# A change to a kernel

A Trainium2 kernel in raw Bass. Each change is traced through the code before it is run; then its result is given, and at the end why.

## The inputs

The reference program's inputs, by name, type and shape:

~~~text
x: float32 [128, 128, 128]
adj: float32 [128, 128, 128]
L0_gnn_W: float32 [128, 128]
L0_gnn_b: float32 [128]
L0_ffn_Wr: float32 [128, 8]
L0_ffn_br: float32 [8]
L0_ffn_ln_g: float32 [8, 128]
L0_ffn_ln_b: float32 [8, 128]
L0_ffn_W1: float32 [8, 128, 512]
L0_ffn_b1: float32 [8, 512]
L0_ffn_W2: float32 [8, 512, 128]
L0_ffn_b2: float32 [8, 128]
~~~

## The kernel

This version passes the check below. Parts that the changes do not touch are left out, as marked.

~~~python
import itertools
from contextlib import ExitStack
import concourse.bass as bass
from concourse import mybir
F32, F16, BF16 = mybir.dt.float32, mybir.dt.float16, mybir.dt.bfloat16
I32, U32, U8 = mybir.dt.int32, mybir.dt.uint32, mybir.dt.uint8
ALU = mybir.AluOpType
ACT = mybir.ActivationFunctionType
AX = mybir.AxisListType
P = 128
EPS = 1e-5
TINY = 1.2e-38
WSCALE = 64.0
GPU = 4
ACT_HI = 10
XN = 4
WB = 16
RING_A, RING_B = 6, 12
AHEAD = 9
HINTS, HINTS_LEFT = 6, 12
WEIGHTS_AT = 16512
def ge(eng, sem, count, most=None):
    if isinstance(count, int) and most is not None:
        count = min(count, most)
    if not isinstance(count, int) or count > 0:
        eng.wait_ge(sem, count)
class Time:
    def __init__(self, ring, i, k, active):
        self.ring, self.i, self.k, self.active = ring, i, k, active
    def unit(self, stage):
        m, r = self.i + (self.k - stage) // self.ring, (self.k - stage) % self.ring
        return self.ring * m + r, m, r
def steps(eng, ring, units, last_stage, step, start_round=None):
    def one(i, k, active):
        if k == 0 and start_round:
            start_round(i)
        step(Time(ring, i, k, active))
    def peeled(t):
        one(t // ring, t % ring, [0 <= t - s < units for s in range(last_stage + 1)])
    for t in range(2 * ring):
        peeled(t)
    with eng.Fori(2, units // ring) as i:
        for k in range(ring):
            one(i, k, [True] * (last_stage + 1))
    for t in range(units // ring * ring, units + last_stage):
        peeled(t)
class Weights:
    def __init__(self, eng, table, lists, tensor, stride, moving_from, order):
        self.eng, self.table, self.stride, self.moving_from = eng, table, stride, moving_from
        self.bytes = tensor[:, :, :].rearrange("p e n -> p (e n)").bitcast(U8)
        self.regs = [eng.alloc_register(f"expert{n}") for n in range(4)]
        self.at, self.order, self.left, self.loaded, self.lists = {}, order, 0, 0, lists
    def load(self):
        flat = self.table[:, :, :].rearrange("o t n -> o (t n)")
        self.eng.load(self.regs, flat[0:1, 2 * self.loaded:2 * self.loaded + 4])
        self.loaded += 2
    def values(self, u):
        if u not in self.at:
            for k, reg in enumerate(self.regs):
                self.at.setdefault(u + k // 2, []).append(self.eng.snap(
                    reg, min_val=0, max_val=7 * self.stride, guaranteed_mod_val=0, out_of_modulus=256))
        return self.at[u]
    def ahead(self):
        for u, n, place in itertools.islice(self.order, HINTS):
            last_column = 0 if place >= self.moving_from else 2 * (P - 1)
            self.eng.to_reg(self.values(u)[n] + (WEIGHTS_AT + 2 * place + last_column))
            self.left += 1
    def of(self, u, n, place):
        self.left -= 1
        return self.bytes[:, bass.ds(self.at[u][n] + 2 * place, 2 * P)].bitcast(F16)
    def used(self):
        if self.left <= HINTS_LEFT:
            self.ahead()
        elif self.left == HINTS_LEFT + HINTS // 2 and self.loaded - 2 in self.at and self.loaded < self.lists:
            self.load()
def pick(ap, u):
    return ap[bass.ds(u, 1)].rearrange("o n c d -> (o n) c d")
def gnn_moe(nc, x, adj, gnn_w, gnn_b, wr, br, ln_g, ln_b, w1, b1, w2, b2, out):
    B, N, D = out.shape
    E, _, H = w1.shape
    HJ = H // P
    TOKENS = B * N
    UNITS = B // GPU
    UW = GPU * P
    PAIRS = E * (E - 1) // 2
    TW = P
    LISTS = TOKENS // TW
    EXTRAS = PAIRS - 1
    HEAD, GROUP, BEFORE = 6, 4, 16
    TILES = LISTS + EXTRAS
    ROW = D + 6
    base_of = [sum(E - 1 - n for n in range(a)) for a in range(E)]
    pair_of = [(a, b) for a in range(E) for b in range(a + 1, E)]
    ROUNDS = B // WB
    LW = 104
    FIRST = HEAD
    DVE_HI = WB - ACT_HI
    FAR = 32768.0
    LATE, LATE_TOO = 96, 64
    SCOLS = PAIRS * (B // 8)
    W1H, W1L, W2H, W2L, B2 = 0, H, 2 * H, 3 * H, 4 * H
    WPE = 4 * H + D
    assert N == P and D == P and B == P and H % TW == 0 and LISTS == P and TW == D
    rows = nc.dram_tensor("token_rows", [TOKENS, ROW], F32).ap()
    x_u, adj_u = x, adj
    rows_u = rows.rearrange("(u c n) f -> u n c f", c=GPU, n=P)
    rows_c = rows.rearrange("(c n) f -> n c f", n=P)
# ... lines 108 to 113 left out
    def list_of(u):
        return tiles[u][1] if tiles[u][0] == "main" else None
    def extra_of(u):
        return tiles[u][1] if tiles[u][0] == "extra" else None
    def mixed_of(u):
        return tiles[u - 1][1] if u and tiles[u - 1][0] == "extra" else None
    def experts_of(u):
        if extra_of(u) is None:
            return (None, None)
        a, b = pair_of[extra_of(u)]
        return (a, b) if base_of[a] == extra_of(u) else (b,)
    def places_of(u):
        return len(experts_of(u))
    def is_gated(u):
        return u < HEAD or extra_of(u) is not None or mixed_of(u) is not None
    def is_stored(u):
        return list_of(u) is not None and u >= HEAD
    def gated_until(u):
        return sum(is_gated(v) for v in range(u + 1))
    def twice_until(u):
        return sum(places_of(v) == 2 for v in range(u + 1))
    def stored_until(u):
        return sum(is_stored(v) for v in range(u % RING_B, u + 1, RING_B))
    with ExitStack() as ctx:
        def sb(name, shape, dt=F32, where=ctx):
            return where.enter_context(nc.sbuf_tensor(name, shape, dt))
        def sem(name):
            return ctx.enter_context(nc.semaphore(name))
# ... lines 142 to 147 left out
        before = sb("before", [P, P], F16)
        ones_h = sb("ones_h", [P, P], F16)
# ... lines 150 to 177 left out
        pair_no = sb("pair_no", [P, PAIRS], F16)
        later = sb("later", [P, B], F16)
        low_no = sb("low_no", [P, P], F16)
        graph_before = sb("graph_before", [P, B, PAIRS], F16)
        iota_t = sb("iota_t", [P, 1])
        pair_ab = sb("pair_ab", [P, 2, PAIRS])
        iota_plain = sb("iota_plain", [P, LISTS - HEAD - EXTRAS])
        list_no = sb("list_no", [P, 1])
        head_at = sb("head_at", [P, HEAD])
        a_ends = sb("a_ends", [P, E - 1])
        logits = sb("logits", [P, B, E])
        list_i = sb("list_i", [P, HEAD], I32)
        rest_i = sb("rest_i", [P, EXTRAS + LISTS - HEAD], I32)
        held_at = sb("held_at", [1, HEAD], I32)
        pair_if = sb("pair_if", [P, 2, PAIRS])
        list_hot = sb("list_hot", [P, PAIRS])
        list_pair = sb("list_pair", [P, 2, LISTS])
        same = sb("same", [P, PAIRS])
        ends_list = sb("ends_list", [P, PAIRS])
        valid = sb("valid", [P, PAIRS])
        pe_at = sb("pe_at", [1, LISTS + 1, 2], I32)
        scales = sb("scales", [P, B, 7])
        wide = sb("r_wide", [P, B, E])
        mask = sb("mask", [P, B, E], BF16)
        sm = {n: sb(f"r_{n}", [P, B]) for n in
# ... lines 203 to 208 left out
            x1 = sb("x1", [P, RING_A, GPU, P], where=a)
# ... lines 210 to 227 left out
        q_h = sb("q_h", [P, B], F16)
# ... lines 229 to 246 left out
        order = sb("order", [P, LISTS])
# ... lines 248 to 254 left out
        list_f = sb("list_f", [P, LISTS])
        list_T = sb("list_T", [P, P])
        after = sb("after", [P, PAIRS])
        q_of = sb("q_of", [P, 1])
        ta = sb("ta", [P, 1])
        tb = sb("tb", [P, 1])
        along = sb("along", [P, 3, P], F16)
        with ExitStack() as early:
            from_before = sb("from_before", [P, B, PAIRS], F16, where=early)
            lo_hot = sb("lo_hot", [P, 2, P, WB], F16, where=early)
            hi_step = sb("hi_step", [P, 2, ACT_HI, LISTS + 1], F16, where=early)
            hi_ge = sb("hi_ge", [P, 2, LISTS + 1, DVE_HI], F16, where=early)
        tile_row = sb("tile_row", [P, RING_B, ROW])
# ... lines 268 to 274 left out
        gates = sb("gates", [P, 8, 2])
        onto = sb("onto", [P, 2, D])
        banks = ctx.enter_context(nc.psum_tensor("banks", [P, 8, 512], F32))
        bank = [banks[:, n, :] for n in range(8)]
# ... lines 279 to 283 left out
        wab_st = sem("wab_st")
# ... lines 285 to 304 left out
        held_st, held_ok, zero_ok, mixed_ok, gate_ok, onto_ok = (sem("b_" + n) for n in (
            "held_st", "held", "zero", "mixed", "gate", "onto"))
        lists_T_ps, lists_T_ok, rest_ps, rest_ok = (sem("x_" + n) for n in ("T_ps", "T", "rest_ps", "rest"))
        pair_ok, start_ok, order_ok, extras_ok, whole_ok = (sem("x_" + n) for n in (
            "pair", "start", "order", "extras", "whole"))
        (xn_ok, xT_ps, xh_ok, xl_ok, z_ps, hh_ok, hid_ok, hl_ok, y_ps, part_ok, res_ok) = (sem("b_" + n) for n in (
            "xn", "xT_ps", "xh", "xl", "z_ps", "hh", "hid", "hl", "y_ps", "part", "res"))
        STAT1, XD, GNN, SUM, STAT2, TURN, LOGITS, STORE, SCALED = 0, 1, 2, 3, 5, 4, 5, 6, 7
        SMALL = 8
        LEAN = 10
        W_LOAD, W_STEP = UNITS - 1, UNITS + 2
        W1_BANK, W1_FREED = (0, 1, 2, 3, 2, 3, 0, 1), (0, 0, 0, 0, 3, 4, 1, 2)
        CONSTS, SEEDS = 14, 3
        SLOT_BANK = (4, 5, 6, 7, 0, 1, 2, 3)
        block = ctx.enter_context(nc.Block())
        def rows_left(eng):
            for r in range(RING_A):
                eng.wait_ge(rows_st[r], 16 * ((UNITS - r + RING_A - 1) // RING_A))
        @block.sync
        def _(sp):
            def step(t):
                if t.active[0]:
                    u, m, r = t.unit(0)
                    ge(sp, x1_ok, u - RING_A + 1)
                    sp.dma_start(x_in[:, r], pick(x_u, u)).then_inc(x_ld[r], 16)
                    ge(sp, adjT_ps, u - RING_A + 1)
                    sp.dma_start(adj_in[:, r], pick(adj_u, u)).then_inc(adj_ld[r], 16)
                if t.active[STORE]:
                    u, m, r = t.unit(STORE)
                    ge(sp, x1_ok, u + 1)
                    sp.dma_start(pick(rows_u, u)[:, :, 0:D], x1[:, r]).then_inc(rows_st[r], 16)
                if isinstance(t.i, int) and 0 <= t.unit(0)[0] - W_LOAD < 4:
                    experts_weights(t.unit(0)[0] - W_LOAD)
            w2_rows = w2.rearrange("e (j p) d -> p (e j) d", p=P)
            w2_cols = w2_f[:, :, :].rearrange("p e (j d) -> p (e j) d", j=HJ)
            def experts_weights(n):
                half = slice(n % 2 * (E // 2), (n % 2 + 1) * (E // 2))
                rows_of = slice(half.start * HJ, half.stop * HJ)
                if n < 2:
                    sp.dma_start(w1_f[:, half, :], w1.rearrange("e p h -> p e h")[:, half, :]).then_inc(w1_ld[n], 16)
                else:
                    sp.dma_start(w2_cols[:, rows_of], w2_rows[:, rows_of]).then_inc(w2_ld[n % 2], 16)
            steps(sp, RING_A, UNITS, STORE, step)
            sp.wait_ge(scale_ok, UNITS)
            sp.wait_ge(wab_ok, 1)
            sp.dma_start(rows_c[:, :, D:ROW], scales[:, :, 1:7]).then_inc(wab_st, 16)
            sp.wait_ge(wab_st, 16)
            rows_left(sp)
            sp.wait_ge(held_st, 16 * HEAD)
            for u in range(TILES - RING_B, TILES):
                sp.wait_ge(out_st[u % RING_B], 16 * stored_until(u))
        @block.gpsimd
        def _(pool):
# ... lines 358 to 361 left out
            pool.affine_select(out=ident[:, :], in_=ident[:, :], compare_op=ALU.not_equal, fill=1.0, base=0,
                               pattern=[[-1, P]], channel_multiplier=1).then_inc(ident_ok, 1)
            pool.wait_ge(wr_zero, 2)
            pool.affine_select(out=centre[:, :], in_=centre[:, :], compare_op=ALU.not_equal, fill=1.0 - 1.0 / D, base=0,
                               pattern=[[-1, P]], channel_multiplier=1).then_inc(wr_zero, 1)
            pool.wait_ge(ident_ok, 2)
            pool.affine_select(out=lean[:, :], in_=ident[:, :], compare_op=ALU.not_equal, fill=-1.0, base=1 - P,
# ... lines 369 to 389 left out
            def const(ins):
                ins.then_inc(consts, 1)
            def tables(t):
                if t == SEEDS:
# ... lines 394 to 398 left out
                    pool.affine_select(out=later[:, :], in_=later[:, :], compare_op=ALU.is_gt, fill=0.0,
                                       base=0, pattern=[[1, B]], channel_multiplier=-1).then_inc(filled, 1)
                    pool.memset(ones_tw[:, :], 1.0).then_inc(filled, 1)
                if t == SEEDS + 1:
# ... lines 403 to 412 left out
                    const(pool.affine_select(out=before[:, :], in_=before[:, :], compare_op=ALU.not_equal, fill=-FAR,
                                             base=0, pattern=[[1, P]], channel_multiplier=-1))
                    const(pool.memset(ones_h[:, :], 1.0))
                    small_ones(((pair_no, [[1, PAIRS]], 0, 0), (low_no, [[1, P]], 0, 0)))
                if t == SEEDS + 2:
                    small_ones(((iota_hi, [[1, LISTS + 1]], -1, 0), (number[:, 0:ACT_HI], [[P, ACT_HI]], 1, 1),
                                (number[:, ACT_HI:WB], [[2 * P, DVE_HI]], 2 * P * ACT_HI + 2, 2),
                                (round_base, [[WB * P, ROUNDS]], 0, 0), (iota_t, [[1, 1]], 0, P)))
                if t == SEEDS + 3:
                    last_tables()
            def small_ones(some):
                for ap, pattern, base, per_row in some:
                    const(pool.iota(ap[...], pattern=pattern, base=base, channel_multiplier=per_row,
                                    allow_small_or_imprecise_dtypes=True))
            def last_tables():
                const(pool.iota(pair_ab[:, 1, :], pattern=[[1, PAIRS]], base=1, channel_multiplier=0,
                                allow_small_or_imprecise_dtypes=True))
                for a in range(E - 1):
                    pool.memset(pair_ab[:, 0, base_of[a]:base_of[a + 1]], float(a + 1))
                pool.iota(iota_plain[:, :], pattern=[[1, LISTS - HEAD - EXTRAS]], base=10, channel_multiplier=0,
                          allow_small_or_imprecise_dtypes=True)
                pool.iota(list_no[:, :], pattern=[[1, 1]], base=10 - HEAD, channel_multiplier=1,
                          allow_small_or_imprecise_dtypes=True)
                pool.iota(head_at[:, :], pattern=[[TW, HEAD]], base=0, channel_multiplier=0,
                          allow_small_or_imprecise_dtypes=True)
                pool.memset(same[:, 0:2], 0.0)
                pool.memset(ends_list[:, 0:1], 0.0)
                pool.memset(ends_list[:, PAIRS - 1:PAIRS], 1.0)
                const(pool.memset(pe_at[:, :, :], 0))
                for a in range(E - 1):
                    end = sum(E - 1 - n for n in range(a + 1))
                    last = pool.memset(a_ends[:, a:a + 1], float(end))
                const(last)
            def high_biases():
                pool.wait_ge(small_ld, 16 * SMALL)
                pool.wait_ge(lean_ok, LEAN)
                pool.wait_ge(y_ok, 3)
                pool.tensor_scalar(b1_hl[0:E, :], b1_in[0:E, :], WSCALE, None, ALU.mult).then_inc(b1_ok, 1)
                pool.wait_ge(b1_ok, 1)
                pool.tensor_scalar(b1_hl[32:32 + E, :], b1_in[32:32 + E, :], WSCALE, None, ALU.mult).then_inc(b1_ok, 1)
                pool.wait_ge(b1_ok, 2)
                pool.tensor_scalar(b2_h[32:33], b2_in[32:33], WSCALE, None, ALU.mult).then_inc(b2_ok, 1)
                pool.wait_ge(b2_ok, 1)
                pool.tensor_scalar(wts[0:1, :, B2:WPE], b2_in[0:1], WSCALE, None, ALU.mult).then_inc(b2_ok, 1)
                pool.wait_ge(b2_ok, 2)
# ... lines 458 to 482 left out
            def then(ins):
                made[0] += 1
                ins.then_inc(pool_link, 1)
                pool.wait_ge(pool_link, made[0])
            s = {n: t[:, :] for n, t in sm.items()}
            pool.wait_ge(share_ok, 1)
            then(pool.tensor_tensor(s["w2"], s["e"], s["w1"], ALU.mult))
            pool.tensor_tensor(s["t1"], s["first"], s["w1"], ALU.mult)
            then(pool.tensor_tensor(s["t2"], s["first"], s["w2"], ALU.mult))
            pool.tensor_tensor(s["w1"], s["w1"], s["t1"], ALU.subtract)
            then(pool.tensor_tensor(s["w2"], s["w2"], s["t2"], ALU.subtract))
            pool.tensor_copy(scales[:, :, 5], s["a"])
            pool.tensor_copy(scales[:, :, 6], q_h[:, :])
            pool.tensor_tensor(scales[:, :, 3], s["w2"], s["t1"], ALU.add)
            pool.tensor_tensor(scales[:, :, 4], s["w1"], s["t2"], ALU.add).then_inc(wab_ok, 1)
            pool.wait_ge(mix_ps, E)
            pool.memset(extra[:, 0:D], 0.0).then_inc(zero_ok, 1)
            def fold(ap, count):
                while count > 1:
                    half = count // 2
                    then(pool.tensor_tensor(ap[..., 0:half], ap[..., 0:half], ap[..., count - half:count], ALU.add))
                    count -= half
            def order_of_lists():
# ... lines 506 to 534 left out
                then(pool.tensor_scalar(spare_no[:, 1:], spare_no[:, 1:], rank[:, 0:1], None, ALU.is_equal))
                pool.tensor_tensor(group[:, :, 0], spare_no[:, 1:], mixed_hot[:, 1:], ALU.add).then_inc(order_ok, 1)
            def extras_tables():
                then(pool.tensor_scalar(inside[:, :], start_lo[:, :], 0.0, None, ALU.is_gt))
                then(pool.tensor_tensor(pair_if[:, :, :], pair_ab[:, :, :],
                                        inside[:, :].unsqueeze(1).to_broadcast([P, 2, PAIRS]), ALU.mult))
                pool.tensor_scalar(pair_if[:, :, :], pair_if[:, :, :], -1.0, None, ALU.add)
                then(pool.tensor_tensor(head_hot[:, :, :], list_at[:, :].unsqueeze(1).to_broadcast([P, HEAD, PAIRS]),
                                        head_at[:, :].unsqueeze(2).to_broadcast([P, HEAD, PAIRS]), ALU.subtract))
                then(pool.tensor_scalar(head_hot[:, :, :], head_hot[:, :, :], 0.0, None, ALU.is_equal))
                then(pool.tensor_tensor(head_hot[:, :, :], head_hot[:, :, :],
                                        pair_no[:, :].unsqueeze(1).to_broadcast([P, HEAD, PAIRS]), ALU.mult))
                then(pool.tensor_tensor(head_hot[:, :, :], head_hot[:, :, :],
                                        ends_list[:, :].unsqueeze(1).to_broadcast([P, HEAD, PAIRS]), ALU.mult))
                fold(head_hot, PAIRS)
                pool.tensor_scalar(held_at[:, :], head_hot[0:1, :, 0], float(D), None, ALU.mult).then_inc(extras_ok, 1)
            pool.wait_ge(start_ok, 1)
            pool.wait_ge(consts, CONSTS)
            order_of_lists()
            extras_tables()
            pool.wait_ge(list_ok, 1)
            pool.wait_ge(wab_st, 16)
            rows_left(pool)
            last_token = pool.to_reg(TOKENS - 1)
            def list_at_hand(u):
                if u < HEAD:
                    return list_i[:, u:u + 1].bitcast(U32)
                n = extra_of(u) - 1 if extra_of(u) else EXTRAS + list_of(u) - HEAD
                return rest_i[:, n:n + 1].bitcast(U32)
            def gather(u):
                r = u % RING_B
                if u == HEAD:
                    pool.wait_ge(rest_ok, 1)
                ge(pool, res_ok, u - RING_B + 1)
                pool.indirect_dma_start(
                    tile_row[:, r, :], None, rows[:, :],
                    bass.IndirectOffsetOnAxis(ap=list_at_hand(u), axis=0),
                    bounds_check=last_token, oob_is_err=False).then_inc(row_ld[r], 16)
            def to_out(u, row, stored):
                pool.indirect_dma_start(
                    out_rows, bass.IndirectOffsetOnAxis(ap=list_at_hand(u), axis=0),
                    row, None, bounds_check=last_token, oob_is_err=False).then_inc(stored, 16)
            def sum_so_far(n):
                if n == 1:
                    pool.wait_ge(zero_ok, 1)
                else:
                    pool.wait_ge(res_ok, at_extra[n - 1] + 1)
                pool.tensor_scalar(onto[:, n % 2], extra[:, (n - 1) * D:n * D], same[:, n:n + 1], None,
                                   ALU.mult).then_inc(onto_ok, 1)
# ... lines 584 to 599 left out
        def _(act):
            def small(dst, src, loaded):
                act.dma_start(dst, src).then_inc(loaded, 16)
# ... lines 603 to 619 left out
            def small_weights():
                act.wait_ge(lean_ok, LEAN)
                act.wait_ge(mix_ok, 1)
                for e in range(E):
                    last = act.activation(mix[:, e, :], lean[:, :], ACT.Copy, scale=lnT[:, e:e + 1])
                last.then_inc(mix_ok, 1)
                act.wait_ge(mix_ok, 2)
                act.activation(mix[:, :, P - 1], lnT[:, E:2 * E], ACT.Copy).then_inc(mix_ok, 1)
# ... lines 628 to 663 left out
            def halves(k):
                if 0 <= k + 1 < E:
                    if (k + 1) % (E // 2) == 0:
                        act.wait_ge(w2_ld[(k + 1) // (E // 2)], 16)
                    act.activation(wts[:, k + 1, W2H:W2H + H], w2_f[:, k + 1, :], ACT.Copy,
                                   scale=WSCALE).then_inc(w2h_ok, 1)
                    act.activation(w2_f[:, k + 1, :], w2_f[:, k + 1, :], ACT.Copy, scale=WSCALE).then_inc(w2s_ok, 1)
                if 0 <= k - 1 < E:
                    act.wait_ge(mix_ps, k)
                    act.activation(wts[:, k - 1, W1H:W1H + H], bank[W1_BANK[k - 1]], ACT.Copy).then_inc(w1h_ok, 1)
# ... lines 674 to 685 left out
            act.activation(graph_before[:, :, :], later[:, :].unsqueeze(2).to_broadcast([P, B, PAIRS]),
                           ACT.Copy).then_inc(wide_ok, 1)
            act.wait_ge(count_ps, 1)
            act.activation(counts[:, :], bank[3][:, SCOLS:SCOLS + PAIRS], ACT.Copy).then_inc(count_ok, 1)
            act.activation(iota_lo[:, :, :], low_no[:, :].unsqueeze(2).to_broadcast([P, P, WB]), ACT.Copy).then_inc(wide_ok, 1)
            act.activation(iota_ge[:, :, :], iota_hi[:, :].unsqueeze(2).to_broadcast([P, LISTS + 1, DVE_HI]),
                           ACT.Copy).then_inc(wide_ok, 1)
            act.wait_ge(slot_ok, 1)
            for n in range(ROUNDS):
# ... lines 695 to 699 left out
            act.wait_ge(tiles_ps, 1)
            act.wait_ge(consts, CONSTS)
            for n in range(2):
                last = act.activation(pe_at[:, 0:LISTS, n], bank[0][0:1, (1 - n) * P:(2 - n) * P],
                                      ACT.Copy, scale=float(2 * WPE))
            last.then_inc(table_ok, 1)
            act.activation(list_pair[:, :, :].rearrange("p n l -> p (n l)"), bank[0][:, P:3 * P], ACT.Copy).then_inc(
                pair_ok, 1)
            def high_x(u):
                act.wait_ge(xT_ps, u + 1)
                ge(act, z_ps, u - 2)
                act.activation(xh[:, u % 3], bank[4 + u % 2][:, 0:P], ACT.Copy).then_inc(xh_ok, 1)
            high_x(0)
            high_x(1)
# ... lines 714 to 727 left out
        def _(pe):
# ... lines 729 to 797 left out
            def to_slots(n, stationary, moving, start=False, stop=False):
                return pe.matmul(bank[n][:, 0:SCOLS].rearrange("p (c q) -> p c q", q=PAIRS), stationary, moving,
                                 start=start, stop=stop)
            def graphs(n):
                return slice(n * (B // 8), (n + 1) * (B // 8))
            def inside_graph(n):
                to_slots(SLOT_BANK[n], before[:, :], onehot[:, :, graphs(n)].rearrange("p q c -> p c q"), start=True)
# ... lines 805 to 818 left out
            for n in range(8):
                if n % 4 == 0:
                    pe.wait_ge(before_ok, n // 4 + 1)
                if n == 7:
                    inside_graph(n)
                to_slots(SLOT_BANK[n], ones_tw[:, :], from_before[:, graphs(n), :], stop=True).then_inc(slot_ps, 1)
            for n in range(ROUNDS):
                pe.wait_ge(acc_used, n + 1)
# ... lines 827 to 831 left out
                    pe.matmul(bank[3 + n % 2][:, 0:LISTS + 1], lo_hot[:, n % 2, :, c], hi,
                              start=(c == 0), stop=(c == WB - 1)).then_inc(acc_ps, 1)
            pe.wait_ge(tiles_ok, 2)
            pe.matmul(bank[0][:, 0:3 * P], ones_h[:, :], along[:, :, :].rearrange("p n l -> p (n l)"), start=True,
                      stop=True).then_inc(tiles_ps, 1)
            pe.wait_ge(w1l_ok, E)
            pe.wait_ge(w2l_ok, E)
# ... lines 839 to 854 left out
            def weight(u, n, place):
                if list_of(u) is not None:
                    return weights.of(list_of(u), n, place)
                return wts[:, experts_of(u)[n], place:place + P]
            def mm(out, stationary, moving, start, stop):
                last = pe.matmul(out, stationary, moving, start=start, stop=stop)
                weights.used()
                return last
            def turn(u):
                pe.wait_ge(xn_ok, u + 1)
                ge(pe, xl_ok, u - 1)
                pe.transpose(bank[4 + u % 2][:, 0:P], xn[:, u % XN], ident[:, :]).then_inc(xT_ps, 1)
# ... lines 867 to 907 left out
        def _(dve):
# ... lines 909 to 983 left out
            def low_of_w1(e):
                dve.wait_ge(w1h_ok, e + 1)
                dve.tensor_tensor(wts[:, e, W1L:W1L + H], bank[W1_BANK[e]], wts[:, e, W1H:W1H + H],
                                  ALU.subtract).then_inc(w1l_ok, 1)
            def low_biases():
                dve.wait_ge(b2_ok, 2)
                dve.wait_ge(b1_ok, 2)
                dve.scalar_tensor_tensor(b1_hl[32:32 + E, :], b1_in[32:32 + E, :], WSCALE, b1_hl[32:32 + E, :], ALU.mult,
                                         ALU.subtract).then_inc(b1_ok, 1)
                dve.scalar_tensor_tensor(wts[32:33, :, B2:WPE], b2_in[32:33], WSCALE, b2_h[32:33], ALU.mult,
                                         ALU.subtract).then_inc(b2_ok, 1)
            made = [0]
            def then(ins):
                made[0] += 1
                ins.then_inc(link, 1)
                dve.wait_ge(link, made[0])
# ... lines 1000 to 1021 left out
            def first_half(k):
                if k == 0:
                    dve.wait_ge(pool_ok, 2)
                    dve.wait_ge(lg_ok, UNITS // 2)
                top_two(0, k)
# ... lines 1027 to 1040 left out
            dve.tensor_tensor(s["first"], s["i0"], s["i1"], ALU.is_lt)
# ... lines 1042 to 1095 left out
            def hot(n):
                cols = slice(WB * n, WB * (n + 1))
                ge(dve, acc_ps, WB * (n - 1))
                dve.wait_ge(hot_eq, n + 1)
                dve.tensor_tensor(lo_hot[:, n % 2], iota_lo[:, :, :],
                                  lo_h[:, cols].unsqueeze(1).to_broadcast([P, P, WB]), ALU.is_equal).then_inc(hot_eq, 1)
                dve.tensor_tensor(hi_ge[:, n % 2], iota_ge[:, :, :],
                                  hi_h[:, WB * n + ACT_HI:WB * (n + 1)].unsqueeze(1).to_broadcast([P, LISTS + 1, DVE_HI]),
                                  ALU.is_ge)
                dve.wait_ge(hot_eq, n + 2)
                dve.tensor_tensor(lo_hot[:, n % 2], lo_hot[:, n % 2],
                                  number[:, :].unsqueeze(1).to_broadcast([P, P, WB]), ALU.mult).then_inc(hot_ok, 1)
            def keep_sums(n):
                dve.wait_ge(acc_ps, WB * n + WB)
                dve.tensor_copy(sums[:, n, :], bank[3 + n % 2][:, 0:LISTS + 1]).then_inc(acc_used, 1)
# ... lines 1111 to 1113 left out
                hot(n)
                keep_sums(n - 1)
            def tiles_experts():
                then(dve.tensor_scalar(after[:, :], ends[:, :], iota_t[:, 0:1], None, ALU.is_le))
                then(dve.tensor_reduce(q_of[:, :], after[:, :], AX.X, ALU.add))
                then(dve.tensor_scalar(after[:, 0:E - 1], a_ends[:, :], q_of[:, 0:1], None, ALU.is_le))
                then(dve.tensor_reduce(ta[:, :], after[:, 0:E - 1], AX.X, ALU.add))
                then(dve.tensor_scalar(tb[:, :], ta[:, :], 0.5, -(E - 1.5), ALU.mult, ALU.add))
                then(dve.tensor_tensor(tb[:, :], tb[:, :], ta[:, :], ALU.mult))
                then(dve.tensor_tensor(tb[:, :], tb[:, :], q_of[:, :], ALU.add))
                then(dve.tensor_scalar(tb[:, :], tb[:, :], 1.0, None, ALU.add))
                dve.wait_ge(order_ok, 1)
                for n, t in enumerate((tb, ta, q_of)):
                    last = dve.tensor_scalar(along[:, n, :], order[:, :], t[:, 0:1], None, ALU.mult)
                last.then_inc(tiles_ok, 1)
            tiles_experts()
            keep_sums(ROUNDS - 1)
            dve.wait_ge(acc_used, 2 + ROUNDS)
            def numbers(some):
                nexts = slice(some.start + 1, some.stop + 1)
                then(dve.tensor_tensor(found[:, :, some], sums[:, :, nexts], sums[:, :, some], ALU.subtract))
                then(dve.scalar_tensor_tensor(based[:, :, some], found[:, :, some], 0.0,
                                              round_base[:, :].unsqueeze(2).to_broadcast([P, ROUNDS, some.stop - some.start]),
                                              ALU.is_gt, ALU.mult))
                then(dve.scalar_tensor_tensor(found[:, :, some], found[:, :, some], 0.5, based[:, :, some],
                                              ALU.mult, ALU.add))
            def tokens(some):
                dve.tensor_reduce(list_f[:, some], found[:, :, some].rearrange("p n s -> p s n"), AX.X,
                                  ALU.add).then_inc(whole_ok, 1)
                if some.start < HEAD:
                    dve.wait_ge(whole_ok, 1)
                    dve.tensor_scalar(list_i[:, some], list_f[:, some], -1.0, None, ALU.add).then_inc(list_ok, 1)
            numbers(slice(0, FIRST))
            tokens(slice(0, FIRST))
            def low_x(u):
                dve.wait_ge(xh_ok, u + 1)
                ge(dve, z_ps, u - 2)
                dve.tensor_tensor(xl[:, u % 3], bank[4 + u % 2][:, 0:P], xh[:, u % 3],
                                  ALU.subtract).then_inc(xl_ok, 1)
            def gate(u):
                r, n = u % RING_B, list_of(u)
                own = list_pair[:, :, n:n + 1] if n is not None else pair_if[:, :, extra_of(u):extra_of(u) + 1]
                if u == 0:
                    dve.wait_ge(pair_ok, 1)
                    dve.wait_ge(extras_ok, 1)
                for k in range(2):
                    last = dve.scalar_tensor_tensor(gates[:, u % 8, k:k + 1], tile_row[:, r, D + 4 + k:D + 5 + k],
                                                    own[:, k], tile_row[:, r, D + 2 + k:D + 3 + k], ALU.is_equal, ALU.mult)
                last.then_inc(gate_ok, 1)
            def mixed(u):
                r, n = u % RING_B, mixed_of(u)
                dve.wait_ge(res_ok, u)
                ge(dve, out_st[r], 16 * (stored_until(u) - 1))
                dve.scalar_tensor_tensor(result[:, r], extra[:, n * D:(n + 1) * D], valid[:, n:n + 1],
                                         tile_row[:, r, 0:D], ALU.mult, ALU.add).then_inc(mixed_ok, 1)
                dve.wait_ge(mixed_ok, n)
            def combine(u):
# ... lines 1171 to 1174 left out
                if is_gated(u):
                    g = [gates[:, u % 8, k:k + 1] for k in range(2)]
                    dve.wait_ge(gate_ok, gated_until(u))
                if u < HEAD:
                    into = held[:, u]
# ... lines 1180 to 1195 left out
            def held_sum(n):
                if n == 0:
                    dve.wait_ge(extras_ok, 1)
                    dve.load(at_held, held_at[0:1, :])
                    dve.wait_ge(res_ok, at_extra[EXTRAS] + 1)
                at = dve.snap(at_held[n], min_val=0, max_val=EXTRAS * D, guaranteed_mod_val=0, out_of_modulus=D)
                dve.tensor_tensor(held[:, n], held[:, n], extra[:, bass.ds(at, D)], ALU.add).then_inc(held_ok, 1)
            def normal_x(u):
                r = u % RING_B
                dve.wait_ge(row_ld[r], 16 * (u // RING_B + 1))
                ge(dve, xT_ps, u - XN + 1)
                dve.tensor_scalar(xn[:, u % XN, 0:D - 1], tile_row[:, r, 0:D - 1], tile_row[:, r, D + 1:D + 2],
                                  tile_row[:, r, D:D + 1], ALU.subtract, ALU.mult).then_inc(xn_ok, 1)
# ... lines 1209 to 1216 left out
            for u in range(TILES):
# ... lines 1218 to 1227 left out
                    low_x(u + 2)
                if u + XN < TILES:
                    normal_x(u + XN)
                if is_gated(u):
                    gate(u)
                if u >= 2:
                    combine(u - 2)
# ... lines 1235 to 1238 left out
def kernel(x, adj, L0_gnn_W, L0_gnn_b, L0_ffn_Wr, L0_ffn_br, L0_ffn_ln_g, L0_ffn_ln_b, L0_ffn_W1,
# ... lines 1240 to 1249 left out
    args = [nc.dram_tensor(n, a.shape, mybir.dt.from_np(a.dtype), kind="ExternalInput").ap()
            for n, a in arrays.items()]
    out = nc.dram_tensor("out", x.shape, F32, kind="ExternalOutput").ap()
# ... lines 1253 to 1255 left out
~~~

## The check

Each version is built for the chip and then run in the instruction-level simulator with its race detector on. The run must end, and the outputs must be finite and agree with the reference within bounds. A version can fail by a data race, a semaphore race, a deadlock, NaN or inf, wrong values, a read of memory that it has not written, or a refusal by the build. The simulator fills memory that was never written with NaN and refuses most reads of bytes that still belong to an earlier tile.

## Change 1, to the kernel above

~~~diff
--- before.py
+++ after.py
@@ -88,9 +88,10 @@
     EXTRAS = PAIRS - 1
     HEAD, GROUP, BEFORE = 6, 4, 16
     TILES = LISTS + EXTRAS
-    ROW = D + 6
+    ROW = D + 7
     base_of = [sum(E - 1 - n for n in range(a)) for a in range(E)]
-    pair_of = [(a, b) for a in range(E) for b in range(a + 1, E)]
+    path = [(a, b) for a in range(E - 1) for b in (range(a + 1, E) if a % 2 == 0 else range(E - 1, a, -1))]
+    number_of = {(a, b): base_of[a] + b - a - 1 for a, b in path}
     ROUNDS = B // WB
     LW = 104
     FIRST = HEAD
@@ -120,8 +121,19 @@
     def experts_of(u):
         if extra_of(u) is None:
             return (None, None)
-        a, b = pair_of[extra_of(u)]
-        return (a, b) if base_of[a] == extra_of(u) else (b,)
+        return (begins_at(extra_of(u)),)
+    def begins_at(n):
+        return (set(path[n]) - set(path[n - 1])).pop()
+    LOW, HIGH, PAIR = D + 4, D + 5, D + 6
+    def rows_of(n):
+        (a, b), new = path[n], begins_at(n)
+        if new == a:
+            return [(LOW, D + 2, a)]
+        if a % 2 and b == a + 1:
+            return [(PAIR, D + 3, number_of[a, b]), (LOW, D + 2, new)]
+        if b == E - 1 and n + 1 < PAIRS:
+            return [(PAIR, D + 3, number_of[a, b]), (PAIR, D + 3, number_of[path[n + 1]])]
+        return [(PAIR, D + 3, number_of[a, b])]
     def places_of(u):
         return len(experts_of(u))
     def is_gated(u):
@@ -180,23 +192,25 @@
         low_no = sb("low_no", [P, P], F16)
         graph_before = sb("graph_before", [P, B, PAIRS], F16)
         iota_t = sb("iota_t", [P, 1])
-        pair_ab = sb("pair_ab", [P, 2, PAIRS])
+        row_no = sb("row_no", [P, 2, PAIRS])
+        new_no = sb("new_no", [P, PAIRS])
+        path_step = sb("path_step", [P, 2, PAIRS])
+        place_no = sb("place_no", [P, PAIRS])
         iota_plain = sb("iota_plain", [P, LISTS - HEAD - EXTRAS])
         list_no = sb("list_no", [P, 1])
         head_at = sb("head_at", [P, HEAD])
-        a_ends = sb("a_ends", [P, E - 1])
         logits = sb("logits", [P, B, E])
         list_i = sb("list_i", [P, HEAD], I32)
         rest_i = sb("rest_i", [P, EXTRAS + LISTS - HEAD], I32)
         held_at = sb("held_at", [1, HEAD], I32)
         pair_if = sb("pair_if", [P, 2, PAIRS])
         list_hot = sb("list_hot", [P, PAIRS])
-        list_pair = sb("list_pair", [P, 2, LISTS])
+        list_pair = sb("list_pair", [P, 2, LISTS + PAIRS])
         same = sb("same", [P, PAIRS])
         ends_list = sb("ends_list", [P, PAIRS])
         valid = sb("valid", [P, PAIRS])
         pe_at = sb("pe_at", [1, LISTS + 1, 2], I32)
-        scales = sb("scales", [P, B, 7])
+        scales = sb("scales", [P, B, 8])
         wide = sb("r_wide", [P, B, E])
         mask = sb("mask", [P, B, E], BF16)
         sm = {n: sb(f"r_{n}", [P, B]) for n in
@@ -255,10 +269,11 @@
         list_f = sb("list_f", [P, LISTS])
         list_T = sb("list_T", [P, P])
         after = sb("after", [P, PAIRS])
-        q_of = sb("q_of", [P, 1])
-        ta = sb("ta", [P, 1])
-        tb = sb("tb", [P, 1])
-        along = sb("along", [P, 3, P], F16)
+        steps_done = sb("steps_done", [P, 2, PAIRS])
+        ab_of = sb("ab_of", [P, 2])
+        along = sb("along", [P, 2, LISTS + PAIRS], F16)
+        other = sb("other", [P, 2, PAIRS])
+        gate_part = sb("gate_part", [P, 2, 2])
         with ExitStack() as early:
             from_before = sb("from_before", [P, B, PAIRS], F16, where=early)
             lo_hot = sb("lo_hot", [P, 2, P, WB], F16, where=early)
@@ -305,8 +320,8 @@
         held_st, held_ok, zero_ok, mixed_ok, gate_ok, onto_ok = (sem("b_" + n) for n in (
             "held_st", "held", "zero", "mixed", "gate", "onto"))
         lists_T_ps, lists_T_ok, rest_ps, rest_ok = (sem("x_" + n) for n in ("T_ps", "T", "rest_ps", "rest"))
-        pair_ok, start_ok, order_ok, extras_ok, whole_ok = (sem("x_" + n) for n in (
-            "pair", "start", "order", "extras", "whole"))
+        pair_ok, start_ok, order_ok, extras_ok, whole_ok, path_ok = (sem("x_" + n) for n in (
+            "pair", "start", "order", "extras", "whole", "path"))
         (xn_ok, xT_ps, xh_ok, xl_ok, z_ps, hh_ok, hid_ok, hl_ok, y_ps, part_ok, res_ok) = (sem("b_" + n) for n in (
             "xn", "xT_ps", "xh", "xl", "z_ps", "hh", "hid", "hl", "y_ps", "part", "res"))
         STAT1, XD, GNN, SUM, STAT2, TURN, LOGITS, STORE, SCALED = 0, 1, 2, 3, 5, 4, 5, 6, 7
@@ -314,7 +329,7 @@
         LEAN = 10
         W_LOAD, W_STEP = UNITS - 1, UNITS + 2
         W1_BANK, W1_FREED = (0, 1, 2, 3, 2, 3, 0, 1), (0, 0, 0, 0, 3, 4, 1, 2)
-        CONSTS, SEEDS = 14, 3
+        CONSTS, SEEDS = 13, 3
         SLOT_BANK = (4, 5, 6, 7, 0, 1, 2, 3)
         block = ctx.enter_context(nc.Block())
         def rows_left(eng):
@@ -347,7 +362,7 @@
             steps(sp, RING_A, UNITS, STORE, step)
             sp.wait_ge(scale_ok, UNITS)
             sp.wait_ge(wab_ok, 1)
-            sp.dma_start(rows_c[:, :, D:ROW], scales[:, :, 1:7]).then_inc(wab_st, 16)
+            sp.dma_start(rows_c[:, :, D:ROW], scales[:, :, 1:8]).then_inc(wab_st, 16)
             sp.wait_ge(wab_st, 16)
             rows_left(sp)
             sp.wait_ge(held_st, 16 * HEAD)
@@ -413,7 +428,12 @@
                     const(pool.affine_select(out=before[:, :], in_=before[:, :], compare_op=ALU.not_equal, fill=-FAR,
                                              base=0, pattern=[[1, P]], channel_multiplier=-1))
                     const(pool.memset(ones_h[:, :], 1.0))
-                    small_ones(((pair_no, [[1, PAIRS]], 0, 0), (low_no, [[1, P]], 0, 0)))
+                    for a in range(E - 1):
+                        last = pool.iota(pair_no[:, base_of[a]:base_of[a + 1]], pattern=[[1 - a % 2 * 2, E - 1 - a]],
+                                         base=number_of[path[base_of[a]]], channel_multiplier=0,
+                                         allow_small_or_imprecise_dtypes=True)
+                    const(last)
+                    small_ones(((low_no, [[1, P]], 0, 0),))
                 if t == SEEDS + 2:
                     small_ones(((iota_hi, [[1, LISTS + 1]], -1, 0), (number[:, 0:ACT_HI], [[P, ACT_HI]], 1, 1),
                                 (number[:, ACT_HI:WB], [[2 * P, DVE_HI]], 2 * P * ACT_HI + 2, 2),
@@ -425,10 +445,8 @@
                     const(pool.iota(ap[...], pattern=pattern, base=base, channel_multiplier=per_row,
                                     allow_small_or_imprecise_dtypes=True))
             def last_tables():
-                const(pool.iota(pair_ab[:, 1, :], pattern=[[1, PAIRS]], base=1, channel_multiplier=0,
+                const(pool.iota(place_no[:, :], pattern=[[1, PAIRS]], base=0, channel_multiplier=0,
                                 allow_small_or_imprecise_dtypes=True))
-                for a in range(E - 1):
-                    pool.memset(pair_ab[:, 0, base_of[a]:base_of[a + 1]], float(a + 1))
                 pool.iota(iota_plain[:, :], pattern=[[1, LISTS - HEAD - EXTRAS]], base=10, channel_multiplier=0,
                           allow_small_or_imprecise_dtypes=True)
                 pool.iota(list_no[:, :], pattern=[[1, 1]], base=10 - HEAD, channel_multiplier=1,
@@ -439,10 +457,6 @@
                 pool.memset(ends_list[:, 0:1], 0.0)
                 pool.memset(ends_list[:, PAIRS - 1:PAIRS], 1.0)
                 const(pool.memset(pe_at[:, :, :], 0))
-                for a in range(E - 1):
-                    end = sum(E - 1 - n for n in range(a + 1))
-                    last = pool.memset(a_ends[:, a:a + 1], float(end))
-                const(last)
             def high_biases():
                 pool.wait_ge(small_ld, 16 * SMALL)
                 pool.wait_ge(lean_ok, LEAN)
@@ -484,7 +498,32 @@
                 made[0] += 1
                 ins.then_inc(pool_link, 1)
                 pool.wait_ge(pool_link, made[0])
+            def along_the_path():
+                then(pool.memset(path_step[:, :, :], 0.0))
+                for a in range(E - 1):
+                    some = slice(base_of[a], base_of[a + 1] - 1)
+                    if some.stop > some.start:
+                        pool.memset(path_step[:, 1, some], 1.0 - a % 2 * 2)
+                    if a < E - 2:
+                        pool.memset(path_step[:, 0, some.stop:some.stop + 1], 1.0)
+                        if a % 2:
+                            pool.memset(path_step[:, 1, some.stop:some.stop + 1], 1.0)
+                for a in range(E - 1):
+                    (_, b), first = path[base_of[a]], base_of[a]
+                    pool.iota(new_no[:, first:base_of[a + 1]], pattern=[[1 - a % 2 * 2, E - 1 - a]], base=b, channel_multiplier=0,
+                              allow_small_or_imprecise_dtypes=True)
+                pool.tensor_scalar(row_no[:, 0, :], pair_no[:, :], 1.0, None, ALU.add)
+                then(pool.memset(row_no[:, 1, :], 0.0))
+                for n in range(1, PAIRS):
+                    terms = rows_of(n)
+                    if terms[0][0] == LOW:
+                        pool.memset(row_no[:, 0, n:n + 1], float(terms[0][2] + 1))
+                        pool.memset(new_no[:, n:n + 1], float(terms[0][2]))
+                    if len(terms) == 2:
+                        pool.memset(row_no[:, 1, n:n + 1], float(terms[1][2] + 1))
+                pool.memset(other[:, 0, 0:1], 0.0).then_inc(path_ok, 1)
             s = {n: t[:, :] for n, t in sm.items()}
+            along_the_path()
             pool.wait_ge(share_ok, 1)
             then(pool.tensor_tensor(s["w2"], s["e"], s["w1"], ALU.mult))
             pool.tensor_tensor(s["t1"], s["first"], s["w1"], ALU.mult)
@@ -492,7 +531,8 @@
             pool.tensor_tensor(s["w1"], s["w1"], s["t1"], ALU.subtract)
             then(pool.tensor_tensor(s["w2"], s["w2"], s["t2"], ALU.subtract))
             pool.tensor_copy(scales[:, :, 5], s["a"])
-            pool.tensor_copy(scales[:, :, 6], q_h[:, :])
+            pool.tensor_scalar(scales[:, :, 6], s["b"], float(2 - E) + E - 1.0, None, ALU.add)
+            pool.tensor_copy(scales[:, :, 7], q_h[:, :])
             pool.tensor_tensor(scales[:, :, 3], s["w2"], s["t1"], ALU.add)
             pool.tensor_tensor(scales[:, :, 4], s["w1"], s["t2"], ALU.add).then_inc(wab_ok, 1)
             pool.wait_ge(mix_ps, E)
@@ -536,14 +576,13 @@
                 pool.tensor_tensor(group[:, :, 0], spare_no[:, 1:], mixed_hot[:, 1:], ALU.add).then_inc(order_ok, 1)
             def extras_tables():
                 then(pool.tensor_scalar(inside[:, :], start_lo[:, :], 0.0, None, ALU.is_gt))
-                then(pool.tensor_tensor(pair_if[:, :, :], pair_ab[:, :, :],
+                then(pool.tensor_tensor(pair_if[:, :, :], row_no[:, :, :],
                                         inside[:, :].unsqueeze(1).to_broadcast([P, 2, PAIRS]), ALU.mult))
-                pool.tensor_scalar(pair_if[:, :, :], pair_if[:, :, :], -1.0, None, ALU.add)
                 then(pool.tensor_tensor(head_hot[:, :, :], list_at[:, :].unsqueeze(1).to_broadcast([P, HEAD, PAIRS]),
                                         head_at[:, :].unsqueeze(2).to_broadcast([P, HEAD, PAIRS]), ALU.subtract))
                 then(pool.tensor_scalar(head_hot[:, :, :], head_hot[:, :, :], 0.0, None, ALU.is_equal))
                 then(pool.tensor_tensor(head_hot[:, :, :], head_hot[:, :, :],
-                                        pair_no[:, :].unsqueeze(1).to_broadcast([P, HEAD, PAIRS]), ALU.mult))
+                                        place_no[:, :].unsqueeze(1).to_broadcast([P, HEAD, PAIRS]), ALU.mult))
                 then(pool.tensor_tensor(head_hot[:, :, :], head_hot[:, :, :],
                                         ends_list[:, :].unsqueeze(1).to_broadcast([P, HEAD, PAIRS]), ALU.mult))
                 fold(head_hot, PAIRS)
@@ -700,10 +739,10 @@
             act.wait_ge(tiles_ps, 1)
             act.wait_ge(consts, CONSTS)
             for n in range(2):
-                last = act.activation(pe_at[:, 0:LISTS, n], bank[0][0:1, (1 - n) * P:(2 - n) * P],
+                last = act.activation(pe_at[:, 0:LISTS, n], bank[0][0:1, n * (LISTS + PAIRS):n * (LISTS + PAIRS) + LISTS],
                                       ACT.Copy, scale=float(2 * WPE))
             last.then_inc(table_ok, 1)
-            act.activation(list_pair[:, :, :].rearrange("p n l -> p (n l)"), bank[0][:, P:3 * P], ACT.Copy).then_inc(
+            act.activation(list_pair[:, :, :].rearrange("p n l -> p (n l)"), bank[0][:, 0:2 * (LISTS + PAIRS)], ACT.Copy).then_inc(
                 pair_ok, 1)
             def high_x(u):
                 act.wait_ge(xT_ps, u + 1)
@@ -832,7 +871,7 @@
                     pe.matmul(bank[3 + n % 2][:, 0:LISTS + 1], lo_hot[:, n % 2, :, c], hi,
                               start=(c == 0), stop=(c == WB - 1)).then_inc(acc_ps, 1)
             pe.wait_ge(tiles_ok, 2)
-            pe.matmul(bank[0][:, 0:3 * P], ones_h[:, :], along[:, :, :].rearrange("p n l -> p (n l)"), start=True,
+            pe.matmul(bank[0][:, 0:2 * (LISTS + PAIRS)], ones_h[:, :], along[:, :, :].rearrange("p n l -> p (n l)"), start=True,
                       stop=True).then_inc(tiles_ps, 1)
             pe.wait_ge(w1l_ok, E)
             pe.wait_ge(w2l_ok, E)
@@ -1114,17 +1153,16 @@
                 hot(n)
                 keep_sums(n - 1)
             def tiles_experts():
+                dve.wait_ge(path_ok, 1)
                 then(dve.tensor_scalar(after[:, :], ends[:, :], iota_t[:, 0:1], None, ALU.is_le))
-                then(dve.tensor_reduce(q_of[:, :], after[:, :], AX.X, ALU.add))
-                then(dve.tensor_scalar(after[:, 0:E - 1], a_ends[:, :], q_of[:, 0:1], None, ALU.is_le))
-                then(dve.tensor_reduce(ta[:, :], after[:, 0:E - 1], AX.X, ALU.add))
-                then(dve.tensor_scalar(tb[:, :], ta[:, :], 0.5, -(E - 1.5), ALU.mult, ALU.add))
-                then(dve.tensor_tensor(tb[:, :], tb[:, :], ta[:, :], ALU.mult))
-                then(dve.tensor_tensor(tb[:, :], tb[:, :], q_of[:, :], ALU.add))
-                then(dve.tensor_scalar(tb[:, :], tb[:, :], 1.0, None, ALU.add))
+                then(dve.tensor_tensor(steps_done[:, :, :], path_step[:, :, :],
+                                       after[:, :].unsqueeze(1).to_broadcast([P, 2, PAIRS]), ALU.mult))
+                then(dve.tensor_reduce(ab_of[:, :], steps_done[:, :, :], AX.X, ALU.add))
+                then(dve.tensor_scalar(ab_of[:, 1:2], ab_of[:, 1:2], 1.0, None, ALU.add))
                 dve.wait_ge(order_ok, 1)
-                for n, t in enumerate((tb, ta, q_of)):
-                    last = dve.tensor_scalar(along[:, n, :], order[:, :], t[:, 0:1], None, ALU.mult)
+                for n in range(2):
+                    dve.tensor_scalar(along[:, n, LISTS:], list_hot[:, :], ab_of[:, n:n + 1], None, ALU.mult)
+                    last = dve.tensor_scalar(along[:, n, 0:LISTS], order[:, :], ab_of[:, n:n + 1], None, ALU.mult)
                 last.then_inc(tiles_ok, 1)
             tiles_experts()
             keep_sums(ROUNDS - 1)
@@ -1150,15 +1188,33 @@
                 ge(dve, z_ps, u - 2)
                 dve.tensor_tensor(xl[:, u % 3], bank[4 + u % 2][:, 0:P], xh[:, u % 3],
                                   ALU.subtract).then_inc(xl_ok, 1)
+            def extras_rows():
+                dve.wait_ge(pair_ok, 1)
+                dve.wait_ge(extras_ok, 1)
+                then(dve.tensor_tensor(other[:, :, :], list_pair[:, :, LISTS:],
+                                       new_no[:, :].unsqueeze(1).to_broadcast([P, 2, PAIRS]), ALU.not_equal))
+                for n in range(2):
+                    then(dve.tensor_tensor(pair_if[:, :, :], pair_if[:, :, :],
+                                           other[:, n, :].unsqueeze(1).to_broadcast([P, 2, PAIRS]), ALU.mult))
+                then(dve.tensor_scalar(pair_if[:, :, :], pair_if[:, :, :], -1.0, None, ALU.add))
             def gate(u):
                 r, n = u % RING_B, list_of(u)
-                own = list_pair[:, :, n:n + 1] if n is not None else pair_if[:, :, extra_of(u):extra_of(u) + 1]
-                if u == 0:
-                    dve.wait_ge(pair_ok, 1)
-                    dve.wait_ge(extras_ok, 1)
-                for k in range(2):
-                    last = dve.scalar_tensor_tensor(gates[:, u % 8, k:k + 1], tile_row[:, r, D + 4 + k:D + 5 + k],
-                                                    own[:, k], tile_row[:, r, D + 2 + k:D + 3 + k], ALU.is_equal, ALU.mult)
+                if n is not None:
+                    for k in range(2):
+                        last = dve.scalar_tensor_tensor(gate_part[:, k, :], tile_row[:, r, LOW:HIGH + 1],
+                                                        list_pair[:, k, n:n + 1], tile_row[:, r, D + 2:D + 4],
+                                                        ALU.is_equal, ALU.mult)
+                    then(last)
+                    dve.tensor_reduce(gates[:, u % 8, :], gate_part[:, :, :], AX.X, ALU.add).then_inc(gate_ok, 1)
+                    return
+                terms = rows_of(extra_of(u))
+                for k, (col, share, _) in enumerate(terms):
+                    to = gates[:, u % 8, 1:2] if len(terms) == 1 else gate_part[:, 0, k:k + 1]
+                    last = dve.scalar_tensor_tensor(to, tile_row[:, r, col:col + 1], pair_if[:, k, extra_of(u):extra_of(u) + 1],
+                                                    tile_row[:, r, share:share + 1], ALU.is_equal, ALU.mult)
+                if len(terms) == 2:
+                    then(last)
+                    last = dve.tensor_tensor(gates[:, u % 8, 1:2], gate_part[:, 0, 0:1], gate_part[:, 0, 1:2], ALU.add)
                 last.then_inc(gate_ok, 1)
             def mixed(u):
                 r, n = u % RING_B, mixed_of(u)
@@ -1228,6 +1284,8 @@
                     low_x(u + 2)
                 if u + XN < TILES:
                     normal_x(u + XN)
+                if u == 0:
+                    extras_rows()
                 if is_gated(u):
                     gate(u)
                 if u >= 2:
~~~

### Trace

1. The hunks in order.
- `ROW` goes from D+6 to D+7. `path` and `number_of` replace `pair_of`.
- `experts_of` gives one expert. `begins_at`, `rows_of`, `LOW`, `HIGH` and `PAIR` are new.
- SBUF: `row_no`, `new_no`, `path_step` and `place_no` are new, and `pair_ab` and `a_ends` go. `list_pair` and `scales` grow.
- SBUF, later group: `steps_done`, `ab_of`, `other` and `gate_part` are new, and `along` is reshaped.
- Semaphore `path_ok` is new, and `CONSTS` goes from 14 to 13.
- The SP store sends `scales[:, :, 1:8]`.
- Pool: `pair_no` is made by seven iotas, `along_the_path` is added, scale column 6 comes from `s["b"]`, and `extras_tables` is edited.
- ACT and PE: bank 0 is used over `2 * (LISTS + PAIRS)` columns.
- DVE: `tiles_experts`, `extras_rows` and `gate` change.

2. Constants. `max_val=7 * self.stride` suggests E = 8, so PAIRS = 28 and `base_of` = 0, 7, 13, 18, 22, 25, 27, 28. The old pair `pair_no`, `low_no` gave two increments. The new `const(last)` and `low_no` also give two. `place_no` replaces the `pair_ab` increment, and the `a_ends` increment is gone, so 14 - 1 = 13. The first six iotas precede `last` on one queue, and each Q7 core takes its share in order, so the count closes.

3. Does `path_step` walk `path`? The start is (0,1).
- Steps 0..5 add 1 to b, giving (0,7). Step 6 adds 1 to a, giving (1,7).
- Steps 7..11 take b down to 2. Step 12 adds 1 to both, giving (2,3).
- Steps 13..16 reach (2,7), and 17 gives (3,7). Steps 18..20 reach (3,4), and 21 gives (4,5).
- Steps 22..23 reach (4,7), and 24 gives (5,7). Step 25 gives (5,6), and 26 gives (6,7). Entry 27 stays 0.

All agree with `path`. `base_of[a + 1]` for a = 6 is `base_of[7]` = 28, which exists.

4. Bank 0. 2 * 156 = 312 fp32 columns fit in 512. `along` is [P, 2, 156], and both 0:128 and 128:156 are written before `tiles_ok`. The a row was index 1 and b index 0. The old `(1 - n)` read a for n = 0, and the new `n * 156` reads a for n = 0. `list_pair` takes all 312. Closed.

5. Row columns. `scales` 5, 6 and 7 land at D+4, D+5 and D+6, which are LOW, HIGH and PAIR. Shares 3 and 4 stay at D+2 and D+3. The constant `float(2 - E) + E - 1.0` is 1.0, so HIGH is `s["b"] + 1`. Whether `s["b"]` holds b - 1 at that point is in left-out lines. The pair number is a(E - 1.5) - a²/2 + (b - 1), so a stored b - 1 is plausible.

6. Is every token covered exactly once per expert?
- Extra 6, (0,7), has new expert 7. Its terms are PAIR 6 and the number of (1,7), both with share D+3.
- Extra 7, (1,7), has new expert 1 with LOW == 1. Extra 12, (1,2), takes its own pair on expert 2 and LOW == 2.
- Extra 13, (2,3), takes PAIR with expert 3. Extra 18, (3,7), takes LOW == 3. Extra 27, (6,7), takes PAIR only.
- An expert that the main tile already holds is removed by `other` through `not_equal`. The main gate then covers it in LOW or HIGH.

A tile starting at (1,4) followed by (2,4) takes expert 4 from the main tile only. The sums are right.

7. Gates. A main gate writes `gate_part` [P,2,2], `then(last)` waits, and the reduce gives [P,2]. Of `gates`, an extra writes only `gates[:, u % 8, 1:2]`. Does `combine` read element 0 for a single expert? The old single case was `(b,)`, whose gate was k = 1. The reading line is left out. Each gated tile gives one `gate_ok`, so `gated_until` holds.

8. `extras_rows` waits for `pair_ok` and `extras_ok`, as the old u = 0 branch did. `new_no` is covered by the earlier `path_ok` wait. Each in-place product is followed by `then`, and extras are gated only after `HEAD`. No cycle arises: `path_ok` is given before Pool waits for `share_ok`.

9. Pool ordering in `along_the_path`. The full memset of `path_step` is waited for before the partial ones. `new_no` iotas and the whole `row_no` writes precede `then(pool.memset(row_no[:, 1, :], 0.0))`, so the later column memsets are ordered. `pair_no` was written before that first waited memset. `row_no` is read after several waits. Closed for these tables.

10. Where do the tables live? `row_no`, `new_no`, `path_step` and `place_no` are created before the `where=a` group, so they have their own bytes. `x1` is indented inside the block of stack `a`. `q_h`, `order`, `along` and `other` come after that block has closed, so their addresses reuse phase-A buffers such as `x1` and its neighbours.

11. Which writes reach that reused region early? `pool.memset(other[:, 0, 0:1], 0.0).then_inc(path_ok, 1)` runs in `along_the_path()`, placed before `pool.wait_ge(share_ok, 1)`. The waits inside the function are only on `pool_link`, Pool's own counter. They order nothing against PE, ACT, DVE or the SP stores reading the last units. Pool's other printed writes to later-group tensors come behind outside waits: the order tables follow `start_ok`. This one has no outside wait of its own.

12. Could an earlier Pool wait close it? Pool's last unit step is in left-out lines and may wait for something downstream of the buffer under `other`. The printed stage numbers put LOGITS at 5 and STORE at 6, so other engines may still use phase-A buffers when Pool has finished its own stage. The exact byte overlap cannot be formed.

13. Space. Growth is about 1.5 KiB: `scales` 512, and `path_step`, `steps_done`, `other` and `list_pair` 224 each, with small ones besides. `along` shrinks by 144. The total cannot be formed. New operands are SBUF ones on Pool and DVE, and the new table in bank 0 is read by ACT only.

14. Weighing. The arithmetic, counts and gate logic close. The hidden meaning of `s["b"]` and the single-gate read in `combine` are lesser risks. The most exposed access is the early one-column write to `other`, in memory reused from phase A with no printed wait on another engine. The forecast is a data race there, with a pass possible if the left-out Pool step orders it.

Verdict before the run: it fails with a data race (chance of passing: 44 in 100).

### Result

The version failed with a data race.

~~~text
RaceCondition: Single-core race (core 0)
WRITE(other) without proper synchronization with prior op READ(x1) that updates rows_st1 to 96, but this WRITE only waited on rows_st1 >= 80. The prior op is SDMA packets on HWDGE queue of SP (qSPDynamicHW) engines 0,1,2,3,4,5,6,7,8,9,10,11,12,13,14,15 (#98 on engine 0).
Prior Instruction I-256 :  SP DMACopy wait:S[a_x1]>=32 out=[dt.float32@token_rows_set+2142720:[[135, 128], [17280, 4], [1, 128]]] in=[dt.float32@x1_set+512:[[3072, 128], [128, 4], [1, 128]]] queue=qSPDynamicHW mode=Copy oob_is_err=True cce_op=AluOpType.bypass single_packet=False ant_dge_precooked=True  update:S[rows_st1]+=16
Current Instruction I-634 :  PL Memset out=[dt.float32@other_set:[[56, 128], [1, 1]]] mode=Const constant=0  update:S[x_path]++1
~~~

## Trying a fix

Step 11 found this: the `path_ok` memset on `other` overlaps `x1` slot 1, while SP's sixth store, raising `rows_st1` to 96, still reads it; Pool is covered only to 80. The signal needs a carrier outside reused memory: `row_no[:, 1, 0:1]`, already zero and persistent.

~~~diff
--- before.py
+++ after.py
@@ -522,5 +522,5 @@
                     if len(terms) == 2:
                         pool.memset(row_no[:, 1, n:n + 1], float(terms[1][2] + 1))
-                pool.memset(other[:, 0, 0:1], 0.0).then_inc(path_ok, 1)
+                pool.memset(row_no[:, 1, 0:1], 0.0).then_inc(path_ok, 1)
             s = {n: t[:, :] for n, t in sm.items()}
             along_the_path()
~~~

`row_no` precedes the `where=a` group, and the loop starts at 1, so column 0 keeps its zero and `path_ok` keeps its count. `other` is then first written in `extras_rows`, after `normal_x` has waited for a gather that follows `rows_left(pool)`. Space is unchanged. The remaining risk is a second fault that this race hid: the meaning of `s["b"]`, the single gate in `combine`, or `list_hot`. A pass is more likely than not. Chance of passing: 73 in 100.

The patched version failed with a data race.

~~~text
RaceCondition: Single-core race (core 0)
WRITE(gate_part) without proper synchronization with prior op READ(gate_part) which is DVE instruction #1030, but this WRITE is only synchronized with DVE instructions through #1029.
Prior Instruction I-22983 : DVE TensorReduce wait:S[r_link]>=52 out=[dt.float32@gates_set:[[16, 128], [1, 2]]] in=[dt.float32@gate_part_set:[[4, 128], [2, 2], [1, 2]]] op=AluOpType.add axis=AxisListType.X  update:S[b_gate]++1
[cut]
~~~

### A second try, on top of the first

The run shows the first fault gone: the message no longer names `other` or `x1`, and a second fault that it hid now shows. The message is cut before the current instruction. DVE's reduce #1030 reads all four columns of `gate_part` and raises `b_gate`, which is `gate_ok`; the unordered write is synchronized only through #1029. In `gate`, `then(last)` waits for the products before the reduce, but nothing waits for the reduce before a following call writes the same `gate_part` tile. Change 1 added this single scratch tile; the old products went straight to `gates`. The two-term extras use the same tile: their `tensor_tensor` reads `gate_part`. Every call gives one `gate_ok`, so one wait at the head of `gate` for `gated_until(u) - 1` covers both forms.

~~~diff
--- before.py
+++ after.py
@@ -1200,4 +1200,5 @@
             def gate(u):
                 r, n = u % RING_B, list_of(u)
+                ge(dve, gate_ok, gated_until(u) - 1)
                 if n is not None:
                     for k in range(2):
~~~

Before tile `u` is gated, exactly `gated_until(u) - 1` increments have been issued, so the wait can always be met, and it covers every earlier reader of `gate_part`. At `u` = 0 the count is 0 and `ge` emits nothing. No bytes are added, and the later increments stay ordered behind the wait. What remains is a third hidden fault, or wrong values through `s["b"]`, `list_hot` or the gate read in `combine`; a pass is likelier. Chance of passing: 77 in 100.

The patched version passed the check.

The passing run confirms in the simulator both the new carrier for `path_ok` and the wait in `gate`; it was not run on a chip. Both cure the faults reported. A second `gate_part` tile, used in turn, would be another place to mend it. The gate scheme of change 1 is kept whole.

## Why change 1 failed

The first fault turns on a rule of the Trainium skill's page "DMA: Bandwidth & Descriptors": only the full completion count shows that a DMA has finished. `rows_left(pool)` supplies that count, but it stands long after `along_the_path()`. Before the change Pool had no signal write in the reused group here: its tables went to `pair_ab` and `a_ends`, allocated ahead of that group, with `consts` as their count. DVE writes all of `other` in `extras_rows`, so the marker was never needed there. On a chip a zero could reach `token_rows`; not run.

The second fault turns on reuse within one engine. The check takes a DVE write over bytes that an earlier DVE instruction reads as ordered only when DVE has waited on a count which covers that reader, or has passed an explicit drain after it. The run does not show whether a chip's DVE would let such a write overtake the read. Before the change there was no shared scratch: each product went straight to its own column of `gates[:, u % 8]`, and eight gate slots stood between reuses.

The trace in hindsight. The forecast of a data race was right. Step 11 decided it, on the reuse found in step 10. Step 12 left open whether an unseen Pool wait closes it; the message settles that and confirms the overlap of `other` with `x1`. The SP store that step 11 named as a possible reader is the one reported. Step 7 followed `gate_part` within one gate and did not ask what orders the next gate's write after the reduce; that was the second fault. Step 14 was therefore wrong to say that the gate logic closes. Steps 5 and 7 also rested on left-out lines (`s["b"]`, the read in `combine`); the two patches touch neither, so the pass supports them in the simulator, not on a chip.

To carry over. When a change adds a write, even one whose only purpose is to carry a semaphore increment, check whether its target lies in a buffer allocated after an earlier stack closed, and whether waits or explicit drains order the write after the last uses of those bytes by every engine and DMA; for a DMA, a wait for its full count shows that, and one for a partial count does not. When it adds a scratch tile that each call reuses, check also what orders the next call's write after the last read.
